# A change to a kernel

A Trainium2 kernel in raw Bass. Each change is traced through the code before it is run; then its result is given, and at the end why.

## The inputs

The reference program's inputs, by name, type and shape:

~~~text
x: float32 [16, 512, 640]
ctx_2048: float32 [16, 512, 1024]
L0_xattn_to_q_w: float32 [640, 640]
L0_xattn_to_k_w: float32 [1024, 640]
L0_xattn_to_v_w: float32 [1024, 640]
L0_xattn_to_k_object_w: float32 [1024, 640]
L0_xattn_to_v_object_w: float32 [1024, 640]
L0_xattn_to_k_others_w: float32 [1024, 640]
L0_xattn_to_v_others_w: float32 [1024, 640]
L0_xattn_to_k_ip_w: float32 [1024, 640]
L0_xattn_to_v_ip_w: float32 [1024, 640]
L0_xattn_to_out_w: float32 [640, 640]
L0_xattn_to_out_b: float32 [640]
~~~

## The kernel

This version passes the check below. Parts that the changes do not touch are left out, as marked.

~~~python
import math
from collections import namedtuple
from contextlib import ExitStack
import concourse.bass as bass
from concourse import mybir
ALU = mybir.AluOpType
ACT = mybir.ActivationFunctionType
AX_X = mybir.AxisListType.X
F32 = mybir.dt.float32
F32R = mybir.dt.float32r
BATCH = 16
TOK = 512
CH = 640
CTX = 1024
HD = 32
P = 128
QC = CH // P
CC = CTX // P
HPU = P // HD
N_TXT, N_OBJ, N_OTH = 77, 4, 4
SMALL = N_TXT + N_OBJ + N_OTH
# ... lines 22 to 24 left out
HI, LO = 0, 1
PASSES = ((HI, HI), (HI, LO), (LO, HI))
IPN = TOK - SMALL + 1
REST_B = BATCH // 2
REST_N = REST_B * REST
TXT_BATCHES = ((0, 5), (5, 10), (10, 13), (13, 16))
TXT_ROWS = ((0, 384), (384, 768), (768, 1024), (1024, 1232))
TXT = len(TXT_BATCHES)
V_TXT = (2, 3, 0, 1)
RUNS = TXT + BATCH
# ... lines 35 to 41 stand in the diff
A11, A12, S4, A22, S1, S2, S3 = range(OPS)
B11, B21, B22, T4, T1, T2, T3 = range(OPS)
PRODUCT_ORDER = (0, 5, 6, 4, 1, 3, 2)
# ... lines 45 to 53 left out
HR = 9
PR = 8
STEPS = 8
QT = TOK // P
KT = TOK // P
PAIRS = HPU * QT // 2
ITEMS = HPU * KT
DUOS = ITEMS // 2
ROWS_S = 3 * HD
TURN = 2 * GROUPS * HPU
ROWS_ST = ROWS_S + 2 * GROUPS
BLOCKS = ((HI, HI), (LO, HI), (HI, LO))
IP = GROUPS - 1
PARTS = ((0, HPU // 2), (HPU // 2, HPU))
PAIRS_UPTO = [2 * to for _, to in PARTS]
PRODUCTS = QC * len(PASSES)
# ... lines 70 to 73 left out
X_EARLY = 3
Y_LAG = 9
Y_SLOT = 5
# ... lines 77 to 89 stand in the diff
PeOps = namedtuple("PeOps", "queries scores rest")
ActOps = namedtuple("ActOps", "rows rest")
DveOps = namedtuple("DveOps", "set_rows keep_queries rows rest")
def attention(nc, d):
    def sem(name):
        return nc.alloc_semaphore(name)
    def at(name, shape, dt, offset):
        return nc.alloc_sbuf_tensor_at(name, shape, dt, offset=offset)
    def size(shape):
        return 4 * math.prod(shape[1:])
# ... lines 100 to 103 left out
    def above(name, shape, dt):
        nonlocal low
        low += size(shape)
        return at(name, shape, dt, low - size(shape))
    pack, values_shape = [P, HPU, TOK], [P, KT, P]
    top, low = nc.sbuf_usable_end // P * P, -(-nc.sbuf_base // P) * P
# ... lines 110 to 122 left out
    q_second, k_second = below("qpack1", pack, F32R), below("kpack1", pack, F32R)
    from_second_packs = top
    qpack = [q_first, q_second] + [below(f"qpack{r}", pack, F32R) for r in range(2, QKR)]
# ... lines 126 to 136 stand in the diff
    st_ps = nc.alloc_psum_tensor("st_ps", [P, 2, 512], F32)
    om_ps = nc.alloc_psum_tensor("om_ps", [P, 2, 512], F32)
    o_ps, m_ps = om_ps[:, 0, :], om_ps[:, 1, :]
    const_in = sem("const_in")
# ... lines 141 to 144 left out
    x_read = sem("x_read")
    rows_in, rows_set = sem("rows_in"), sem("rows_set")
    q_acc, q_hi, q_lo = sem("q_acc"), sem("q_hi"), sem("q_lo")
# ... lines 148 to 153 stand in the diff
    row_max = sem("row_max")
    sm_sub = sem("sm_sub")
    sm_exp = sem("sm_exp")
# ... lines 157 to 197 left out
    def sync_ops(sp):
# ... lines 199 to 217 left out
        def pack_queries(u):
            r = u % QKR
            if u >= QKR:
                sp.wait_ge(st_done, DUOS * (u - QKR + 1))
            sp.wait_ge(q_lo, u + 1)
            for n, (part, _) in enumerate(BLOCKS):
                sp.dma_start(qpack[r][n * HD:(n + 1) * HD, :, :].bitcast(F32), q_out[:, part, :].bitcast(F32)).then_inc(q_packed[r], 16)
# ... lines 225 to 253 left out
                sp.dma_start(output_rows(w), d["xT"][b, rows, :]).then_inc(res_last[w - LAST], 16)
        def first_values():
            load_values(0)
# ... lines 257 to 264 stand in the diff
            sp.dma_start(small_rows, d["group_rows"]).then_inc(rows_in, 16)
        def slot(w):
            if w <= TAIL and unit(w - Y_SLOT):
# ... lines 268 to 277 left out
            if w == TAIL + 1:
                load_residual(w - Y_SLOT + 2)
            if w == TAIL + 2:
# ... lines 281 to 288 stand in the diff
                load_residual(w - Y_SLOT + 1)
            if w == TAIL + 1:
                store_output(w - Y_SLOT + 1)
# ... lines 292 to 305 left out
            sp.wait_ge(y_last, 16 * QC)
        return SyncOps(load_rows, pack_keys, pack_queries, first_values, first_lse, rest)
# ... lines 308 to 314 stand in the diff
        def split_wo(c):
            pool.wait_ge(wo_in[c], 16)
            nc.gpsimd.tensor_copy(wo[:, HI, c, :], wo_raw[:, c, :]).then_inc(w_hi, 1)
            pool.wait_ge(w_hi, c + 1)
            nc.gpsimd.tensor_tensor(wo[:, LO, c, :], wo_raw[:, c, :], wo[:, HI, c, :].bitcast(F32),
                                    ALU.subtract).then_inc(w_lo, 1)
        def split_x(m, c):
            pool.wait_ge(x_in[c], 16 * (m // QC))
            nc.gpsimd.tensor_copy(xs[:, HI, c, :], x_raw[:, c, :]).then_inc(x_hi, 1)
            pool.wait_ge(x_hi, m - QC + c + 1)
            nc.gpsimd.tensor_tensor(xs[:, LO, c, :], x_raw[:, c, :], xs[:, HI, c, :].bitcast(F32),
                                    ALU.subtract).then_inc(x_lo, 1)
        def less_max(u, h):
# ... lines 328 to 330 left out
            nc.gpsimd.tensor_tensor(txt, txt, over_keys(m_txt, N_TXT), ALU.add).then_inc(sm_sub, 1)
            nc.gpsimd.tensor_tensor(two, two, over_keys(m_two, N_OBJ), ALU.add).then_inc(sm_sub, 1)
# ... lines 333 to 355 left out
    def pe_ops(pe):
        def scores(u, p):
# ... lines 358 to 363 left out
            for z in range(2):
                t = t0 + z
                last = nc.tensor.matmul(s_ps[:, n % 2, z, :], qpack[r][0:ROWS_S, j, t * P:(t + 1) * P],
                                        kpack[r][0:ROWS_S, j, :], start=True, stop=True)
            last.then_inc(s_done, 1)
        def scores_t(u, duo):
# ... lines 370 to 380 left out
            for z in range(2):
                kt, j = (2 * duo + z) // HPU, (2 * duo + z) % HPU
                last = nc.tensor.matmul(transposed(u, duo)[:, z, :], kpack[r][0:ROWS_ST, j, kt * P:(kt + 1) * P],
                                        qpack[r][0:ROWS_ST, j, :], start=True, stop=True)
            last.then_inc(st_done, 1)
        def values(u, kt):
# ... lines 387 to 392 left out
            for j in range(HPU):
                last = nc.tensor.matmul(o_ps[j * HD:(j + 1) * HD, :], vt[r][:, kt, j * HD:(j + 1) * HD],
                                        probs[:, (ITEMS * u + HPU * kt + j) % PR, :], start=(kt == 0), stop=(kt == KT - 1))
            last.then_inc(pv_done, 1)
        def queries(u, products):
# ... lines 398 to 403 stand in the diff
            for n in products:
                c, (pw, px) = n // len(PASSES), PASSES[n % len(PASSES)]
                if u > 0 and u % QC == 0 and n % len(PASSES) == 0:
                    pe.wait_ge(x_lo, u - QC + c + 1)
                last = nc.tensor.matmul(m_ps[:, :], wq[:, pw, c, cols], xs[:, px, c, :], start=(n == 0),
                                        stop=(n == PRODUCTS - 1))
                if u % QC == QC - 1 and n % len(PASSES) == len(PASSES) - 1 and c < QC - 1:
                    last.then_inc(x_read, 1)
            if products[-1] == PRODUCTS - 1:
                last.then_inc(q_acc, 1)
        def output(w, products):
            if products[0] == 0:
                if w == 0:
                    pe.wait_ge(w_lo, QC)
                if unit(w + Y_LAG - 1):
                    pe.wait_ge(q_lo, w + Y_LAG)
                elif w > 0:
                    pe.wait_ge(y_added, w)
            cols = slice(w % QC * P, (w % QC + 1) * P)
            for n in products:
# ... lines 424 to 426 left out
                last = nc.tensor.matmul(m_ps[:, :], wo[:, pw, z, cols], heads[:, (w // QC * QC + z) % HR, po, :],
                                        start=(n == 0), stop=(n == PRODUCTS - 1))
            if products[-1] == PRODUCTS - 1:
                last.then_inc(y_done, 1)
        def output_chunk(w, z):
            pe.wait_ge(o_lo, LAST + z + 1)
            if z == 0:
                if w < LAST + 2:
                    pe.wait_ge(s_exp, PAIRS * UNITS)
# ... lines 436 to 442 left out
        def output_last(w):
            pe.wait_ge(o_lo, UNITS)
            for n, (pw, po) in enumerate(PASSES):
# ... lines 446 to 451 stand in the diff
            if k in q_at:
                if unit(w + 4):
                    queries(w + 4, range(*q_at[k]))
# ... lines 455 to 461 stand in the diff
                    values(w - 1, 2)
                    values(w - 1, 3)
# ... lines 464 to 469 stand in the diff
                    scores(u, p)
                products_at(w, k, Q_BEHIND_FIRST if alone else Q_BEHIND, Y_BEHIND)
# ... lines 472 to 495 left out
        return PeOps(queries, scores, rest)
    def act_ops(act):
# ... lines 498 to 503 stand in the diff
            at = (ITEMS * u + x) % PR
            nc.scalar.activation(probs[:, at:at + 2, :], transposed(u, duo), ACT.Exp).then_inc(p_done, 1)
        def ip_sums(u, p):
            j, t0, n, r = p // 2, 2 * (p % 2), PAIRS * u + p, u % VR
            act.wait_ge(s_max, 2 * (n + 1))
            for z in range(2):
                t = t0 + z
                last = nc.scalar.activation(s_ps[:, n % 2, z, SMALL:TOK], s_ps[:, n % 2, z, SMALL:TOK], ACT.Exp,
                                            bias=negmax[:, r, IP, j, t:t + 1],
                                            accum_out=sums[:, r, IP, j, t:t + 1])
            last.then_inc(s_exp, 1)
        def small_exp(u, h):
            act.wait_ge(sm_sub, 4 * u + 2 * (h + 1))
            part = small[:, QT * PARTS[h][0]:QT * PARTS[h][1], :]
            nc.scalar.activation(part, part, ACT.Exp).then_inc(sm_exp, 1)
# ... lines 519 to 551 left out
    def dve_ops(dve):
# ... lines 553 to 580 left out
        def neg_lse(u):
            hi, lo = (neglse2[:, :, part, :, :].rearrange("p t g j -> p g j t") for part in (HI, LO))
            dve.wait_ge(ln_done, u + 1)
            nc.vector.tensor_tensor(neglse[:, :, :, :], negmax[:, u % VR, :, :, :], logs[:, :, :, :],
                                    ALU.subtract).then_inc(lse_step, 1)
            dve.wait_ge(lse_step, 3 * u + 1)
            nc.vector.tensor_copy(hi, neglse[:, :, :, :]).then_inc(lse_step, 1)
            dve.wait_ge(lse_step, 3 * u + 2)
            nc.vector.tensor_tensor(lo, neglse[:, :, :, :], hi.bitcast(F32), ALU.subtract).then_inc(lse_step, 1)
# ... lines 590 to 594 left out
        def keep_queries(u):
            dve.wait_ge(q_acc, u + 1)
            if u > 0:
                dve.wait_ge(q_packed[(u - 1) % QKR], 16 * len(BLOCKS) * use(u - 1, QKR))
            nc.vector.tensor_scalar(q_out[:, HI, :], m_ps[:, :], SCALE, None, ALU.mult).then_inc(q_hi, 1)
            dve.wait_ge(q_hi, u + 1)
# ... lines 601 to 606 stand in the diff
                dve.wait_ge(y_done, (u - HR) // QC * QC + QC)
            nc.vector.tensor_copy(heads[:, u % HR, HI, :], o_ps[:, :]).then_inc(o_hi, 1)
        def heads_lo(u):
            dve.wait_ge(o_hi, u + 1)
            nc.vector.tensor_tensor(heads[:, u % HR, LO, :], o_ps[:, :], heads[:, u % HR, HI, :].bitcast(F32),
                                    ALU.subtract).then_inc(o_lo, 1)
        def add_output(w):
            if w == 0:
                dve.wait_ge(const_in, 16)
# ... lines 616 to 623 left out
        def slot(w):
            for k in range(STEPS):
# ... lines 626 to 632 left out
                if k == 0:
                    if unit(w + 1):
                        small_sums(w + 1, 1)
                    if w > LAST + Y_SLOT:
                        add_output(w - Y_SLOT - 1)
                if k == 1 and unit(w + 2):
                    small_max(w + 2, 0)
# ... lines 640 to 645 stand in the diff
                        turn_lse(w + 1)
                    if w < LATE and unit(w - Y_SLOT):
                        add_output(w - Y_SLOT + max(w - TAIL, 0))
# ... lines 649 to 652 left out
        def first_rows(m, k):
# ... lines 654 to 661 left out
            if k in (2, 5) and unit(m - 2):
                small_max(m - 2, k // 5)
# ... lines 664 to 675 stand in the diff
    wq, wq_raw, xs, x_raw = att.wq, att.wq_raw, att.xs, att.x_raw
    v_ps, k_ps, t_ps = att.s_ps, att.st_ps, att.om_ps
    def sem(name):
        return nc.alloc_semaphore(name)
    def at(name, shape, dt, offset):
        return nc.alloc_sbuf_tensor_at(name, shape, dt, offset=offset)
    def size(*shape):
        return 4 * math.prod(shape)
    def both(name, shape, offset):
# ... lines 685 to 701 stand in the diff
    w_small = [at(f"w_small{h}", [P, CC, CH], F32, in_halves + h * size(CC, CH)) for h in range(2)]
    in_c_small = in_halves + 2 * size(CC, CH)
    c_small = at("c_small", [P, CC, 2 * N_SM], F32, in_c_small)
    s_rows = at("s_rows", [P, CH], F32, in_c_small + size(CC, 2 * N_SM))
    eye = at("eye", [P, P], F32, in_c_small + size(CC, 2 * N_SM) + size(CH))
    assert in_c_small + size(CC, 2 * N_SM) + size(CH) + size(P) <= end
# ... lines 708 to 715 stand in the diff
    a21 = at("a21_raw", [P, CC2, CH2], F32, in_parts)
# ... lines 717 to 725 stand in the diff
    c_in = [[sem(f"c_in{b}_{n}") for n in range(CC)] for b in range(2)]
    half_in = [sem(f"half_in{h}") for h in range(2)]
# ... lines 728 to 733 left out
    piece_hi, piece_lo = sem("piece_hi"), sem("piece_lo")
    a_sum, t_sum = sem("a_sum"), sem("t_sum")
    k_acc, k_hi, k_lo, k_fill = sem("k_acc"), sem("k_hi"), sem("k_lo"), sem("k_fill")
    v_acc, v_sb = sem("v_acc"), sem("v_sb")
    g_acc, g_first, g_add, g_whole = sem("g_acc"), sem("g_first"), sem("g_add"), sem("g_whole")
    s_acc, s_sb = sem("s_acc"), sem("s_sb")
    t_done, ks_hi, ks_lo = sem("t_done"), sem("ks_hi"), sem("ks_lo")
# ... lines 741 to 746 stand in the diff
        return first - first % 2, last + last % 2
    K_LOAD = list(range(TXT)) + [TXT + 2 + b for b in range(BATCH)]
    V_LOAD = {2: 2, 3: 3, 0: TXT, 1: TXT + 1}
# ... lines 750 to 756 left out
    def width(run):
        if is_txt(run):
            first, last = txt_tokens(run)
# ... lines 760 to 770 left out
    def k_cols(run):
        if not is_txt(run):
            return SM, 1, IPN - 1
        return 0, k_from(run) % 2, (TXT_BATCHES[run][1] - TXT_BATCHES[run][0]) * N_TXT
    def tiles(run):
        v0, v1 = TXT_ROWS[run]
# ... lines 777 to 782 stand in the diff
        v_all += len(tiles(run))
    def tile_pair(g):
# ... lines 785 to 801 left out
    ORDER = []
    for run in range(TXT):
        ORDER += [("k", run, m) for m in range(QC)]
        ORDER += {1: [("s", 0, 0)], 2: [("s", 1, 0)], 3: [("t", 0, 0)]}.get(run, [])
    for run in V_TXT:
        ORDER += [("v", run, t) for t in range(len(tiles(run)))]
# ... lines 808 to 814 stand in the diff
        at, n = ORDER.index(first), 0
        for i, count in enumerate(counts):
            SPLITS.setdefault(ORDER[at + i], []).extend((kind, which, n + z) for z in range(count))
            n += count
    SPLITS[ORDER[0]] = [(kind, which, n) for n in range(CC) for kind, which in (("w", "k_txt"), ("c", 0))]
# ... lines 820 to 829 left out
    for part in range(len(OP_PARTS)):
        SPLITS.setdefault(("v", 1, part), []).append(("o", 0, part))
    for g in range(TILE_PAIRS - 1):
        SUMS[("g", g, 0)] = ("o", g + 1)
        for part in range(len(OP_PARTS)):
            SPLITS.setdefault(("g", g, part), []).append(("o", g + 1, part))
    for n in range(CC):
        SPLITS.setdefault(("g", n + 4, 4), []).append(("w", "k_ip", n))
# ... lines 838 to 858 stand in the diff
        return v_ps[:, (v_base[run] + t) % 2, half, :]
    def k_place(run, m):
        if run == 0 and m >= 2:
            return (t_ps[:, 0, :], t_ps[:, 1, :], v_ps[:, 1, 0, :])[m - 2]
        return k_ps[:, (k_base(run) + m) % 2, :]
    def sync_part(sp):
        def load_c(load, n):
            run, b = LOAD_RUN[load], buffer(load)
            rows = slice(n * P, (n + 1) * P)
            if n == 0:
                if 2 <= load < TXT:
                    sp.wait_ge(k_acc, k_base(load - 1))
                elif TXT <= load < TXT + 2:
                    sp.wait_ge(v_acc, v_base[V_TXT[load - TXT + 1]])
                elif TXT + 2 <= load < TXT + 4:
                    sp.wait_ge(g_acc, OPS * (TILE_PAIRS - 1 + load - TXT - 2))
                elif load >= TXT + 4:
                    sp.wait_ge(k_acc, k_base(run - 1))
# ... lines 877 to 883 stand in the diff
                sp.dma_start(w_small[h][:, n, z * S_COLS:(z + 1) * S_COLS],
                             d[f"{part}_{g}"][n * P:(n + 1) * P, cols]).then_inc(half_in[h], 16)
# ... lines 886 to 892 left out
        def load_pair(g):
            if g >= 2:
                sp.wait_ge(piece_lo, split_upto(*(("o", g - 2, part) for part in range(len(OP_PARTS)))))
            for h, (src, first, rows) in enumerate(tile_pair(g)):
                sp.dma_start(pair[g % 2][:, h, :, :, 0:rows].rearrange("p a n t -> p (a n) t"),
                             src[:, first:first + rows].rearrange("(n p) t -> p n t", p=P)).then_inc(pair_in[g % 2], 16)
# ... lines 899 to 911 left out
        for n in range(CC):
            load_w("v_txt", n)
        for n in range(CC):
# ... lines 915 to 921 stand in the diff
        load_quarter(w_ops_raw[:, LO, A12, :, :], 1, 0)
        for n in range(CC):
# ... lines 924 to 933 left out
        for b in range(2):
            for n in range(CC):
                load_c(K_LOAD[TXT + b], n)
        load_c_small()
# ... lines 938 to 943 stand in the diff
            if b == 5:
                sp.wait_ge(s_acc, 4)
# ... lines 946 to 949 left out
        first = att.sync_ops(sp)
        for r in range(2):
# ... lines 952 to 971 stand in the diff
                act.wait_ge(wq_in[n], 16)
                nc.scalar.activation(wq[:, HI, n, :], wq_raw[:, n, :], ACT.Copy).then_inc(piece_hi, 1)
            elif kind == "x":
                act.wait_ge(x_in[n], 16)
# ... lines 976 to 982 stand in the diff
                nc.scalar.activation(c[b][:, HI, n, 0:wd], c_raw[b][:, LO, n, 0:wd], ACT.Copy).then_inc(piece_hi, 1)
            elif kind == "a":
                act.wait_ge(a_sum, 4)
                nc.scalar.activation(w_ops[:, HI, which, :, :], w_ops_raw[:, LO, which, :, :], ACT.Copy).then_inc(piece_hi, 1)
            else:
                (i0, i1), rows = OP_PARTS[n], pair_rows(which)
                if n == 0:
                    slot_free(act, which)
                    act.wait_ge(pair_in[which % 2], 32 * (which // 2 + 1))
                    raw = pair[which % 2][:, 0, :, :, 0:rows]
                elif n == 1:
                    raw = pair[which % 2][:, 1, 1:2, :, 0:rows]
                else:
                    act.wait_ge(t_sum, 4 * (which + 1))
                    raw = ops_raw[which % 2][:, LO, i0:i1, :, 0:rows]
                nc.scalar.activation(ops[which % 2][:, HI, i0:i1, :, 0:rows], raw, ACT.Copy).then_inc(piece_hi, 1)
        def keep_k(run, m):
            k0, (to, at, n) = k_base(run) + m, k_cols(run)
            act.wait_ge(k_acc, k0 + 1)
# ... lines 1002 to 1008 stand in the diff
            act.wait_ge(k_lo, k0 + 1)
            if not is_txt(run):
                act.wait_ge(k_fill, k0 - k_base(TXT) + 1)
            for part in (HI, LO):
# ... lines 1013 to 1019 left out
                nc.scalar.dma_start(dst, src.bitcast(F32)).then_inc(k_stored[k0 % KR], 16)
# ... lines 1021 to 1097 left out
        first = att.act_ops(act)
        for i, step in enumerate(ORDER):
# ... lines 1100 to 1102 left out
            if i > 0:
                store(ORDER[i - 1])
            if step in FIRST_EXP:
# ... lines 1106 to 1111 stand in the diff
            if kind == "q":
                hi, lo, raw = wq[:, HI, n, :], wq[:, LO, n, :], wq_raw[:, n, :]
# ... lines 1114 to 1120 stand in the diff
            elif kind == "a":
                hi, lo, raw = w_ops[:, HI, which, :, :], w_ops[:, LO, which, :, :], w_ops_raw[:, LO, which, :, :]
            else:
                (i0, i1), rows, r = OP_PARTS[n], pair_rows(which), which % 2
                hi, lo = ops[r][:, HI, i0:i1, :, 0:rows], ops[r][:, LO, i0:i1, :, 0:rows]
                raw = (pair[r][:, 0, :, :, 0:rows], pair[r][:, 1, 1:2, :, 0:rows], ops_raw[r][:, LO, i0:i1, :, 0:rows])[n]
            nc.vector.tensor_tensor(lo, raw, hi.bitcast(F32), ALU.subtract).then_inc(piece_lo, 1)
        def weight_sums():
# ... lines 1129 to 1131 left out
            nc.vector.tensor_tensor(s3, a11, a21[:, :, :], ALU.subtract).then_inc(a_sum, 1)
            dve.wait_ge(a_sum, 1)
            nc.vector.tensor_tensor(s2, s1, a11, ALU.subtract).then_inc(a_sum, 1)
            dve.wait_ge(a_sum, 3)
            nc.vector.tensor_tensor(s4, a12, s2, ALU.subtract).then_inc(a_sum, 1)
# ... lines 1137 to 1155 left out
        def keep_pair(g, n):
# ... lines 1157 to 1173 left out
            elif n == 5:
                dve.wait_ge(v_stored[r], 16 * len(range(r, v_all, 2)) + 32 * len(range(r, g, 2)))
                nc.vector.tensor_tensor(v_out[0:rows, r, 0, CH2:CH], pair_bank(g, A22), u2, ALU.add).then_inc(g_add, 1)
            elif n == 6:
                nc.vector.tensor_tensor(v_out[0:rows, r, 1, 0:CH2], pair_bank(g, S4), u2, ALU.add).then_inc(g_add, 1)
        def keep_t():
            dve.wait_ge(ks_hi, 2)
            nc.vector.tensor_tensor(k_small[:, LO, 0:4, :].rearrange("p m t -> p (m t)"), t_ps[:, 0, :],
                                    k_small[:, HI, 0:4, :].rearrange("p m t -> p (m t)").bitcast(F32),
                                    ALU.subtract).then_inc(ks_lo, 1)
            nc.vector.tensor_tensor(k_small[:, LO, 4, :], t_ps[:, 1, 0:P], k_small[:, HI, 4, :].bitcast(F32),
                                    ALU.subtract).then_inc(ks_lo, 1)
        first = att.dve_ops(dve)
        for step in ORDER:
            kind, a, b = step
            if step in SUMS:
                if SUMS[step][0] == "a":
                    weight_sums()
                else:
# ... lines 1193 to 1214 stand in the diff
            pool.wait_ge(k_hi, k0 + 1)
            src = k_small[:, :, m, :].rearrange("p a (g t) -> p a g t", g=2)[:, :, :, b * N_OBJ:(b + 1) * N_OBJ]
            nc.gpsimd.tensor_copy(k_out[:, k0 % KR, :, 0:SM].rearrange("p a (g t) -> p a g t", g=2), src).then_inc(k_fill, 1)
# ... lines 1218 to 1224 stand in the diff
                    first.copy_rows(2)
# ... lines 1226 to 1233 stand in the diff
                pe.wait_ge(piece_lo, split_upto(("c", 0, q)))
                for m in range(QC):
                    for z, (pw, px) in enumerate(PASSES):
                        last = nc.tensor.matmul(k_place(0, m)[:, 0:k_width(0)], w0[:, pw, q, m * P:(m + 1) * P],
                                                c[0][:, px, q, 0:k_width(0)], start=(q == 0 and z == 0),
                                                stop=(q == CC - 1 and z == len(PASSES) - 1))
                    if q == CC - 1:
                        last.then_inc(k_acc, 1)
        first = att.pe_ops(pe)
        def first_scores(n):
            if n == 0:
                pe.wait_ge(g_add, 5 * TILE_PAIRS)
                pe.wait_ge(g_whole, TILE_PAIRS)
            first.scores(n // PAIRS, n % PAIRS)
        def k_block(run, m):
            k0, n, name, b = k_base(run) + m, k_width(run), "k_txt" if is_txt(run) else "k_ip", buffer(K_LOAD[run])
# ... lines 1250 to 1253 left out
                pe.wait_ge(g_whole, TILE_PAIRS - 1)
            pe.wait_ge(k_lo, k0 - 1 if k0 >= QC + 2 else 2)
            for q in range(CC):
# ... lines 1257 to 1263 stand in the diff
                    last.then_inc(k_acc, 1)
                if (run, m, q) in FIRST_S:
                    first_scores(FIRST_S[(run, m, q)])
        def v_tile(run, t):
            v0, (a, rows), b = v_base[run] + t, tiles(run)[t], buffer(V_LOAD[run])
            if t == 0:
                pe.wait_ge(piece_lo, split_upto(("c", V_LOAD[run], CC - 1), ("w", "v_txt", CC - 1)))
            if v0 == 1:
                pe.wait_ge(k_lo, QC)
            elif v0 >= 2:
                pe.wait_ge(v_sb, v0 - 1)
            for half in range(2):
                for q in range(CC):
                    for z, (px, pw) in enumerate(PASSES):
                        last = nc.tensor.matmul(v_place(run, t, half)[0:rows, 0:CH2], c[b][:, px, q, a:a + rows],
# ... lines 1279 to 1281 left out
        def product(g, n):
# ... lines 1283 to 1304 left out
            for q in range(CC2):
                for z, (px, pw) in enumerate(PASSES):
                    last = nc.tensor.matmul(pair_bank(g, i), ops[r][:, px, i, q, 0:rows], w_ops[:, pw, i, q, :],
# ... lines 1308 to 1310 left out
        def small(n):
# ... lines 1312 to 1315 left out
            else:
                pe.wait_ge(ks_lo, 2)
            pe.wait_ge(half_in[h], 32 * CC * (n // 2 + 1))
            for q in range(CC):
                for g in range(2):
                    last = nc.tensor.matmul(t_ps[g * N_SM:(g + 1) * N_SM, h, 0:S_COLS],
# ... lines 1322 to 1324 left out
            last.then_inc(s_acc, 1)
        def small_transposes():
            pe.wait_ge(eye_in, 16)
            pe.wait_ge(s_sb, 2)
            for m in range(QC):
                last = nc.tensor.transpose(t_ps[:, m // 4, m % 4 * P:(m % 4 + 1) * P], s_rows[:, m * P:(m + 1) * P], eye[:, :])
            last.then_inc(t_done, 1)
        for kind, a, b in ORDER:
            if kind == "k" and a == 0:
# ... lines 1334 to 1347 stand in the diff
            elif kind == "g":
                product(a, b)
            elif kind == "s":
                small(a)
# ... lines 1352 to 1358 stand in the diff
    with ExitStack() as ctx:
        block = ctx.enter_context(nc.Block())
# ... lines 1361 to 1386 left out
def kernel(**inputs):
# ... lines 1388 to 1391 left out
    x, context = _np.asarray(inputs["x"]), _np.asarray(inputs["ctx_2048"])
    host = {"xT": x.transpose(0, 2, 1), "ctxT": context.transpose(0, 2, 1)}
    by_channel = context.transpose(2, 0, 1)
    at = 0
# ... lines 1396 to 1403 left out
    rows = _np.zeros((2 * GROUPS, TOK), _np.float32)
# ... lines 1405 to 1413 left out
    d["kT"] = nc.dram_tensor("kT", (BATCH, 2, CH, TOK), F32, kind="Internal").ap()
# ... lines 1415 to 1421 left out
~~~

## The check

Each version is built for the chip and then run in the instruction-level simulator with its race detector on. The run must end, and the outputs must be finite and agree with the reference within bounds. A version can fail by a data race, a semaphore race, a deadlock, NaN or inf, wrong values, a read of memory that it has not written, or a refusal by the build. The simulator fills memory that was never written with NaN and refuses most reads of bytes that still belong to an earlier tile.

## Change 1, to the kernel above

~~~diff
--- before.py
+++ after.py
@@ -35,7 +35,8 @@
 S_COLS = CH // 2
 N_SM = BATCH * N_OBJ
 SM = N_OBJ + N_OTH
-KR = 5
+KR = 4
+DEFER = 3
 K_COLS = SM + IPN
 CH2, CC2 = CH // 2, CC // 2
 OPS = 7
@@ -77,13 +78,16 @@
 Y_AHEAD = {1: (0, 4), 2: (5, 10), 3: (10, 13)}
 Y_BEHIND = {1: (4, 5), 3: (13, 15)}
 FIRST = 4
+LATE_KEYS = {0: {1: (0, 8), 2: (8, 16), 3: (16, 24)}, 1: {0: (0, 6), 1: (6, 12), 2: (12, 18), 3: (18, 24)},
+             2: {0: (0, 6), 1: (6, 12), 2: (12, 18), 3: (18, 24)}}
 LAST = UNITS - QC
 LATE = UNITS - 2
 TAIL = UNITS - FIRST
 Y_LATE = {0: [(LAST, 0)], 1: [(LAST, 1)], 2: [(LAST + 1, 0)], 3: [(LAST + 1, 1)], 4: [(UNITS - 1, 0), (UNITS - 1, 1)], 5: [(LAST, 2)], 6: [(LAST + 1, 2)], 7: [(UNITS - 1, 2)]}
 Y_LAST = {3: [(LAST, 3)], 5: [(LAST + 1, 3)], 7: [(UNITS - 1, 3)]}
 Attention = namedtuple("Attention", "sync_ops pool_ops pe_ops act_ops dve_ops wq wq_raw xs x_raw s_ps st_ps om_ps "
-                                    "from_second_packs from_values")
+                                    "from_second_packs from_values from_late_weights from_late_context small_stored")
+LateKeys = namedtuple("LateKeys", "weights context staging k_stored k_fill")
 Projections = namedtuple("Projections", "sync scalar vector gpsimd tensor")
 SyncOps = namedtuple("SyncOps", "load_rows pack_keys pack_queries first_values first_lse rest")
 PoolOps = namedtuple("PoolOps", "copy_rows less_max rest")
@@ -126,11 +130,13 @@
     k_early = [k_first, k_second] + [below(f"kpack{r}", pack, F32R) for r in range(2, QKR - 1)]
     vt = [below(f"vt{r}", values_shape, F32) for r in range(VR)]
     from_values = top
+    probs = above("probs", [P, PR, TOK], F32)
     kpack = k_early + [above(f"kpack{QKR - 1}", pack, F32R)]
+    from_late_weights = low + size([P, FIRST - 1, 2, TOK])
+    heads = above("heads", [P, HR, 2, TOK], F32R)
+    from_late_context = low
     wo_raw = at("wo_raw", [P, QC, CH], F32, low + QC * CH * 4)
     wo = above("wo", [P, 2, QC, CH], F32R)
-    probs = above("probs", [P, PR, TOK], F32)
-    heads = above("heads", [P, HR, 2, TOK], F32R)
     out = above("out", [P, OR, TOK], F32)
     bias = above("bias", [P, QC], F32)
     s_ps = nc.alloc_psum_tensor("s_ps", [P, 2, 2, 512], F32)
@@ -148,6 +154,8 @@
     q_packed = [sem(f"q_packed{r}") for r in range(QKR)]
     k_packed = [sem(f"k_packed{r}") for r in range(QKR)]
     v_in = [sem(f"v_in{r}") for r in range(VR)]
+    late_acc, late_hi, late_lo = sem("late_acc"), sem("late_hi"), sem("late_lo")
+    late_stored, small_stored = sem("late_stored"), sem("small_stored")
     s_done = sem("s_done")
     s_max = sem("s_max")
     s_exp = sem("s_exp")
@@ -257,8 +265,16 @@
             load_values(1)
         def first_lse():
             pack_lse(0)
+        def store_late(j):
+            m = QC - DEFER + j
+            sp.wait_ge(late_lo, j + 1)
+            for part in (HI, LO):
+                sp.dma_start(d["kT"][BATCH - 1, part, m * P:(m + 1) * P, SMALL:TOK],
+                             d["late"].staging[:, part, :].bitcast(F32)).then_inc(late_stored, 16)
+        def load_bias():
+            sp.wait_ge(late_stored, 32 * DEFER)
+            sp.dma_start(bias[:, :], d["bias"]).then_inc(const_in, 16)
         def load_wo():
-            sp.dma_start(bias[:, :], d["bias"]).then_inc(const_in, 16)
             for c in range(QC):
                 sp.dma_start(wo_raw[:, c, :], d["wo"][c * P:(c + 1) * P, :]).then_inc(wo_in[c], 16)
         def load_rows():
@@ -281,8 +297,12 @@
                 store_output(LAST - 1)
             if unit(w + 1):
                 pack_lse(w + 1)
-            if w == 2:
+            if w < DEFER:
+                store_late(w)
+            if w == DEFER - 1:
                 load_wo()
+            if w == DEFER:
+                load_bias()
             if w <= TAIL and unit(w - Y_SLOT):
                 store_output(w - Y_SLOT)
             if w == TAIL:
@@ -308,7 +328,7 @@
     def pool_ops(pool):
         def copy_rows(r):
             pool.wait_ge(rows_set, r)
-            pool.wait_ge(sm_sub, 4 if r < FIRST - 1 else 4 * (FIRST - 2))
+            pool.wait_ge(sm_sub, 4 * (FIRST - 2))
             nc.gpsimd.tensor_copy(kpack[r][ROWS_S:ROWS_ST, :, :],
                                   kpack[0][ROWS_S:ROWS_ST, :, :].bitcast(F32)).then_inc(rows_set, 1)
             pool.wait_ge(rows_set, r + 1)
@@ -398,6 +418,8 @@
             if products[0] == 0:
                 if unit(u - Y_LAG):
                     pe.wait_ge(y_added, u - Y_LAG + 1)
+                elif FIRST <= u < FIRST + DEFER:
+                    pe.wait_ge(late_lo, u - FIRST + 1)
                 elif u > 0:
                     pe.wait_ge(q_lo, u)
             cols = slice(u % QC * P, (u % QC + 1) * P)
@@ -446,6 +468,16 @@
                 last = nc.tensor.matmul(product_bank(w), wo[:, pw, QC - 1, (w - LAST) * P:(w - LAST + 1) * P],
                                         heads[:, (UNITS - 1) % HR, po, :], start=False, stop=(n == len(PASSES) - 1))
             last.then_inc(y_done, 1)
+        def late_keys(j, products):
+            m, keys = QC - DEFER + j, d["late"]
+            if products[0] == 0:
+                pe.wait_ge(q_lo, FIRST + j)
+            for n in products:
+                q, (pw, px) = n // len(PASSES), PASSES[n % len(PASSES)]
+                last = nc.tensor.matmul(m_ps[:, 0:IPN], keys.weights[:, m, pw, q, :], keys.context[:, px, q, :],
+                                        start=(n == 0), stop=(n == CC * len(PASSES) - 1))
+            if products[-1] == CC * len(PASSES) - 1:
+                last.then_inc(late_acc, 1)
         def products_at(w, k, q_at, y_at):
             if k in y_at and unit(w - Y_SLOT):
                 output(w - Y_SLOT + max(w - TAIL, 0), range(*y_at[k]))
@@ -455,7 +487,7 @@
                 else:
                     output(w - Y_SLOT + 1 + w - TAIL, range(*q_at[k]))
         def slot(w):
-            alone = w < Y_SLOT and (w + 4) % QC > 0
+            alone = DEFER <= w < Y_SLOT
             for k in range(STEPS):
                 scores_t(w, k)
                 if k == 0 and w > 0:
@@ -464,6 +496,8 @@
                 if k == 4:
                     values(w, 0)
                     values(w, 1)
+                if w < DEFER and k in LATE_KEYS[w]:
+                    late_keys(w, range(*LATE_KEYS[w][k]))
                 products_at(w, k, Q_AHEAD_FIRST if alone else Q_AHEAD, Y_AHEAD)
                 u, p = pair_at(w, k + 1)
                 if unit(u):
@@ -498,6 +532,12 @@
         def prob(u, duo):
             x = 2 * duo
             act.wait_ge(st_done, DUOS * u + duo + 1)
+            if (u, duo) == (0, 0):
+                act.wait_ge(small_stored, 32 * DEFER)
+                act.wait_ge(d["late"].k_fill, QC * BATCH - DEFER)
+            if (u, duo) == (0, 1):
+                for r in range(KR):
+                    act.wait_ge(d["late"].k_stored[r], 32 * len(range(r, QC * RUNS - DEFER, KR)))
             kt_done = KT * u + (x + 1 - PR) // HPU + 1
             if kt_done > 0:
                 act.wait_ge(pv_done, kt_done)
@@ -601,6 +641,15 @@
             nc.vector.scalar_tensor_tensor(out=q_out[:, LO, :], in0=m_ps[:, :], scalar=SCALE,
                                            in1=q_out[:, HI, :].bitcast(F32), op0=ALU.mult,
                                            op1=ALU.subtract).then_inc(q_lo, 1)
+        def keep_late(j):
+            staging = d["late"].staging
+            dve.wait_ge(late_acc, j + 1)
+            if j > 0:
+                dve.wait_ge(late_stored, 32 * j)
+            nc.vector.tensor_copy(staging[:, HI, :], m_ps[:, 1:IPN]).then_inc(late_hi, 1)
+            dve.wait_ge(late_hi, j + 1)
+            nc.vector.tensor_tensor(staging[:, LO, :], m_ps[:, 1:IPN], staging[:, HI, :].bitcast(F32),
+                                    ALU.subtract).then_inc(late_lo, 1)
         def heads_hi(u):
             dve.wait_ge(pv_done, KT * (u + 1))
             if u >= HR:
@@ -640,6 +689,8 @@
                 if k == 2 and unit(w - 1):
                     heads_hi(w - 1)
                     heads_lo(w - 1)
+                if k == 4 and w < DEFER:
+                    keep_late(w)
                 if k == 4:
                     if unit(w + 1):
                         neg_lse(w + 1)
@@ -664,12 +715,11 @@
             if k == 4 and unit(m - 2):
                 small_sums(m - 2, 0)
         def rest():
-            keep_queries(FIRST - 1)
             for w in range(UNITS + Y_SLOT + 1):
                 slot(w)
         return DveOps(set_rows, keep_queries, first_rows, rest)
     return Attention(sync_ops, pool_ops, pe_ops, act_ops, dve_ops, wq, wq_raw, xs, x_raw, s_ps, st_ps, om_ps,
-                     from_second_packs, from_values)
+                     from_second_packs, from_values, from_late_weights, from_late_context, small_stored)
 def project_context(nc, d):
     d["kT_txt"] = nc.dram_tensor("kT_txt", (2, CH, BATCH * N_TXT), F32, kind="Internal").ap()
     att = d["attention"] = attention(nc, d)
@@ -685,17 +735,22 @@
         return at(name, shape, F32R, offset), at(f"{name}_raw", shape, F32, offset)
     base, end = -(-nc.sbuf_base // P) * P, nc.sbuf_usable_end // P * P
     w_size, c_size, ops_size = size(2, CC, CH), size(2, CC, IPN), size(2, OPS, CC2, P)
-    in_w2 = base
-    in_c0 = in_w2 + w_size
-    in_k_out = in_c0 + c_size
-    in_k_small = in_k_out + -(-size(KR, 2, K_COLS) // P) * P
-    in_c1 = in_k_small + size(2, QC, 2 * N_SM)
+    pair_size, k_small_size = size(2, 2, CC2, P), size(2, QC, 2 * N_SM)
+    in_k_small = base
+    in_k_out = base + -(-k_small_size // (8 * P)) * 8 * P
+    in_w2 = att.from_late_weights - size(QC - DEFER, 2, CC, P)
+    in_c0 = att.from_late_context
+    in_c1 = in_c0 + ops_size
     in_top = in_c1 + c_size
-    assert in_top <= att.from_second_packs and in_c1 <= att.from_values
+    in_late = in_c0 + c_size
+    assert in_k_out + size(KR, 2, K_COLS) <= in_w2 and in_w2 + w_size <= in_c0
+    assert in_top <= att.from_second_packs and in_c1 <= att.from_values and in_late + size(2, IPN - 1) <= att.from_values
     w2, w2_raw = both("w_split2", [P, 2, CC, CH], in_w2)
+    w_ip, w_ip_raw = both("w_split_ip", [P, QC, 2, CC, P], in_w2)
     c0, c0_raw = both("ctx_split0", [P, 2, CC, IPN], in_c0)
     c1, c1_raw = both("ctx_split1", [P, 2, CC, IPN], in_c1)
     k_out = at("k_out", [P, KR, 2, K_COLS], F32R, in_k_out)
+    k_late = at("k_late", [P, 2, IPN - 1], F32R, in_late)
     k_small = at("k_small", [P, 2, QC, 2 * N_SM], F32R, in_k_small)
     w0, w0_raw = both("w_split0", [P, 2, CC, CH], in_top)
     in_halves = in_top + w_size
@@ -708,8 +763,7 @@
     ops0, ops0_raw = both("tok_ops0", [P, 2, OPS, CC2, P], in_c0)
     ops1, ops1_raw = both("tok_ops1", [P, 2, OPS, CC2, P], in_c1)
     ops, ops_raw = (ops0, ops1), (ops0_raw, ops1_raw)
-    pair_size = size(2, 2, CC2, P)
-    in_pair0, in_pair1 = in_c0 + ops_size, in_c1 + ops_size
+    in_pair0, in_pair1 = in_k_out, in_c1 + ops_size
     pair = [at("tok_pair0", [P, 2, 2, CC2, P], F32, in_pair0), at("tok_pair1", [P, 2, 2, CC2, P], F32, in_pair1)]
     in_parts = in_pair0 + pair_size
     x_part, u2_part, u3_part = (at(name, [P, CH2], F32, in_parts + i * size(CH2)) for i, name in enumerate(("x_part", "u2_part", "u3_part")))
@@ -717,9 +771,9 @@
     v_out = at("v_out", [P, 2, 2, CH], F32, in_pair1 + pair_size)
     in_w_ops = end - size(2, OPS, CC2, CH2)
     w_ops, w_ops_raw = both("w_ops", [P, 2, OPS, CC2, CH2], in_w_ops)
-    assert in_parts + max(3 * size(CH2), size(CC2, CH2)) <= in_k_small
+    assert in_parts + max(3 * size(CH2), size(CC2, CH2)) <= in_w2
     assert in_pair1 + pair_size + size(2, 2, CH) <= in_w_ops
-    w, w_raw = {"k_txt": w0, "v_txt": w2, "k_ip": w2}, {"k_txt": w0_raw, "v_txt": w2_raw, "k_ip": w2_raw}
+    w, w_raw = {"k_txt": w0, "v_txt": w2}, {"k_txt": w0_raw, "v_txt": w2_raw}
     c, c_raw = (c0, c1), (c0_raw, c1_raw)
     w0_in, w2_in = ([sem(f"w{i}_in{n}") for n in range(CC)] for i in (0, 2))
     w_in, w_landed = {"k_txt": w0_in, "v_txt": w2_in, "k_ip": w2_in}, {"k_txt": 16, "v_txt": 16, "k_ip": 32}
@@ -741,6 +795,7 @@
     k_stored = [sem(f"k_stored{r}") for r in range(KR)]
     v_stored = [sem(f"v_stored{r}") for r in range(2)]
     sv_stored = sem("sv_stored")
+    d["late"] = LateKeys(w_ip, c0, k_late, k_stored, k_fill)
     def txt_tokens(run):
         (b0, b1), (v0, v1) = TXT_BATCHES[run], TXT_ROWS[run]
         first, last = min(b0 * N_TXT, v0), max(b1 * N_TXT, v1)
@@ -777,6 +832,11 @@
         return [(a + v0 - txt_tokens(run)[0], n) for a, n in v_tiles(v1 - v0)]
     def k_base(run):
         return run * QC
+    K_ALL = k_base(RUNS) - DEFER
+    def k_slots(run):
+        return range(QC if run < RUNS - 1 else QC - DEFER)
+    def stored_upto(r, blocks):
+        return 32 * len(range(r, blocks, KR))
     v_base, v_all = {}, 0
     for run in V_TXT:
         v_base[run] = v_all
@@ -808,7 +868,7 @@
     for g in range(TILE_PAIRS):
         ORDER += [("g", g, n) for n in range(OPS)]
     for run in range(TXT, RUNS):
-        ORDER += [("k", run, m) for m in range(QC)]
+        ORDER += [("k", run, m) for m in k_slots(run)]
         ORDER += {TXT + 1: [("s", 2, 0)], TXT + 2: [("s", 3, 0)]}.get(run, [])
     SPLITS, SUMS = {}, {}
     def spread(kind, which, first, counts):
@@ -838,21 +898,27 @@
     spread("c", K_LOAD[TXT], ("g", TILE_PAIRS - 1, 3), (2, 2, 2, 2))
     for run in range(TXT + 1, RUNS):
         spread("c", K_LOAD[run], ("k", run - 1, 1), (2, 2, 2, 2))
+    def sooner(back, m):
+        i = m - back * QC - DEFER
+        return RUNS + i // QC, i % QC
     for n in range(QC):
-        SPLITS.setdefault(("k", RUNS - 3, n), []).extend((("q", 0, n), ("x", 0, n)))
+        SPLITS.setdefault(("k", *sooner(3, n)), []).extend((("q", 0, n), ("x", 0, n)))
     NUMBER = {piece: n for n, piece in enumerate(piece for step in ORDER for piece in SPLITS.get(step, ()))}
     def split_upto(*pieces):
         return 1 + max(NUMBER[piece] for piece in pieces)
-    FIRST_S = {at: n for n, at in enumerate(
-        [(RUNS - 2, *x) for x in ((2, 1), (2, 4), (2, 7), (3, 2), (3, 5), (4, 0), (4, 3), (4, 6))]
-        + [(RUNS - 1, *x) for x in ((1, 3), (1, 5), (1, 7), (2, 2), (2, 5), (2, 7), (3, 3), (3, 7), (4, 3), (4, 7))])}
-    FIRST_EXP = {("k", RUNS - 2, 1): (0, 2), ("k", RUNS - 2, 2): (2, 4), ("k", RUNS - 2, 3): (4, 7), ("k", RUNS - 2, 4): (7, 8),
-                 ("k", RUNS - 1, 0): (8, 10), ("k", RUNS - 1, 1): (10, 13), ("k", RUNS - 1, 2): (13, 15),
-                 ("k", RUNS - 1, 3): (15, 17), ("k", RUNS - 1, 4): (17, 18)}
-    FIRST_MAX = {("k", RUNS - 2, 1): (0, 3), ("k", RUNS - 2, 2): (3, 5), ("k", RUNS - 2, 3): (5, 8),
-                 ("k", RUNS - 1, 0): (8, 11), ("k", RUNS - 1, 1): (11, 14),
-                 ("k", RUNS - 1, 2): (14, 16), ("k", RUNS - 1, 3): (16, 18)}
-    FIRST_LESS = {(RUNS - 2, 3): (0, 0), (RUNS - 2, 4): (0, 1), (RUNS - 1, 1): (1, 0), (RUNS - 1, 2): (1, 1)}
+    FIRST_S = {(*sooner(back, m), q): n for n, (back, m, q) in enumerate(
+        [(2, *x) for x in ((2, 1), (2, 4), (2, 7), (3, 2), (3, 5), (4, 0), (4, 3), (4, 6))]
+        + [(1, *x) for x in ((1, 3), (1, 5), (1, 7), (2, 2), (2, 5), (2, 7), (3, 3), (3, 7))])}
+    FIRST_EXP = {("k", *sooner(2, 1)): (0, 2), ("k", *sooner(2, 2)): (2, 4), ("k", *sooner(2, 3)): (4, 7), ("k", *sooner(2, 4)): (7, 8),
+                 ("k", *sooner(1, 0)): (8, 10), ("k", *sooner(1, 1)): (10, 13), ("k", *sooner(1, 2)): (13, 15),
+                 ("k", *sooner(1, 3)): (15, 16)}
+    FIRST_MAX = {("k", *sooner(2, 1)): (0, 3), ("k", *sooner(2, 2)): (3, 5), ("k", *sooner(2, 3)): (5, 8),
+                 ("k", *sooner(1, 0)): (8, 11), ("k", *sooner(1, 1)): (11, 14),
+                 ("k", *sooner(1, 2)): (14, 16)}
+    FIRST_LESS = {sooner(2, 3): (0, 0), sooner(2, 4): (0, 1), sooner(1, 1): (1, 0), sooner(1, 2): (1, 1)}
+    FIRST_Q = {sooner(2, 0): 0, sooner(2, 2): 1, sooner(1, 1): 2}
+    FIRST_KEPT = {("k", *sooner(2, 0)): 0, ("k", *sooner(2, 2)): 1, ("k", *sooner(1, 0)): 2}
+    FIRST_LAST = range(PAIRS * 2, PAIRS * 2 + 2)
     def first_step(n):
         return (n + PAIRS + STEPS - 2) // STEPS, (n + PAIRS + STEPS - 2) % STEPS
     def v_place(run, t, half):
@@ -877,7 +943,19 @@
             src = d["ctxT_txt"][rows, slice(*txt_tokens(run))] if is_txt(run) else d["ctxT"][run - TXT, rows, TOK - IPN:TOK]
             sp.dma_start(c_raw[b][:, LO, n, 0:width(run)], src).then_inc(c_in[b][n], 16)
         def load_w(name, n):
-            sp.dma_start(w_raw[name][:, LO, n, :], d[name][n * P:(n + 1) * P, :]).then_inc(w_in[name][n], 16)
+            rows = d[name][n * P:(n + 1) * P, :]
+            if name == "k_ip":
+                sp.dma_start(w_ip_raw[:, :, LO, n, :], rows.rearrange("p (m c) -> p m c", c=P)).then_inc(w_in[name][n], 16)
+            else:
+                sp.dma_start(w_raw[name][:, LO, n, :], rows).then_inc(w_in[name][n], 16)
+        def store_late_small():
+            sp.wait_ge(ks_lo, 2)
+            cols = slice((BATCH - 1) * N_OBJ, BATCH * N_OBJ)
+            for m in range(QC - DEFER, QC):
+                for part in (HI, LO):
+                    sp.dma_start(d["kT"][BATCH - 1, part, m * P:(m + 1) * P, N_TXT:SMALL].rearrange("p (g t) -> p g t", g=2),
+                                 k_small[:, part, m, :].rearrange("p (g t) -> p g t", g=2)[:, :, cols].bitcast(F32))\
+                        .then_inc(att.small_stored, 16)
         def load_halves(part, h, n):
             cols = slice(h * S_COLS, (h + 1) * S_COLS)
             for z, g in enumerate(("obj", "oth")):
@@ -915,7 +993,7 @@
             load_c(3, n)
         sp.wait_ge(t_done, 1)
         for r in range(KR):
-            sp.wait_ge(k_stored[r], 32 * TXT)
+            sp.wait_ge(k_stored[r], stored_upto(r, k_base(TXT)))
         load_quarter(w_ops_raw[:, LO, A11, :, :], 0, 0)
         load_quarter(a21[:, :, :], 0, 1)
         load_quarter(w_ops_raw[:, LO, A22, :, :], 1, 1)
@@ -938,6 +1016,7 @@
         for h in range(2):
             for n in range(CC):
                 load_halves("v", h, n)
+        store_late_small()
         for b in range(2, BATCH - 1):
             for n in range(CC):
                 load_c(K_LOAD[TXT + b], n)
@@ -952,20 +1031,20 @@
             sp.wait_ge(v_stored[r], 16 * len(range(r, v_all, 2)) + 32 * len(range(r, TILE_PAIRS, 2)))
         first.load_rows()
         for r in range(KR):
-            sp.wait_ge(k_stored[r], 32 * (TXT + 1))
+            sp.wait_ge(k_stored[r], stored_upto(r, k_base(TXT + 1)))
         first.pack_keys(0)
         first.pack_keys(1)
+        first.pack_queries(0)
+        first.pack_queries(1)
         for n in range(CC):
             load_c(K_LOAD[RUNS - 1], n)
-        first.pack_queries(0)
-        first.pack_queries(1)
         sp.wait_ge(k_acc, k_base(RUNS - 1))
-        first.first_values()
         first.pack_keys(2)
         first.pack_queries(2)
+        first.first_values()
         first.first_lse()
         for r in range(KR):
-            sp.wait_ge(k_stored[r], 32 * RUNS)
+            sp.wait_ge(k_stored[r], stored_upto(r, K_ALL))
     def scalar_part(act):
         def split_hi(kind, which, n):
             if kind == "q":
@@ -976,7 +1055,10 @@
                 nc.scalar.activation(xs[:, HI, n, :], x_raw[:, n, :], ACT.Copy).then_inc(piece_hi, 1)
             elif kind == "w":
                 act.wait_ge(w_in[which][n], w_landed[which])
-                nc.scalar.activation(w[which][:, HI, n, :], w_raw[which][:, LO, n, :], ACT.Copy).then_inc(piece_hi, 1)
+                if which == "k_ip":
+                    nc.scalar.activation(w_ip[:, :, HI, n, :], w_ip_raw[:, :, LO, n, :], ACT.Copy).then_inc(piece_hi, 1)
+                else:
+                    nc.scalar.activation(w[which][:, HI, n, :], w_raw[which][:, LO, n, :], ACT.Copy).then_inc(piece_hi, 1)
             elif kind == "c":
                 b, wd = buffer(which), width(LOAD_RUN[which])
                 act.wait_ge(c_in[b][n], landed(which))
@@ -1002,7 +1084,7 @@
             if run == TXT and m == 0:
                 act.wait_ge(g_add, 5 * TILE_PAIRS)
             if k0 >= KR:
-                act.wait_ge(k_stored[k0 % KR], 32 * (k0 // KR))
+                act.wait_ge(k_stored[k0 % KR], stored_upto(k0 % KR, k0))
             nc.scalar.activation(k_out[:, k0 % KR, HI, to:to + n], k_place(run, m)[:, at:at + n], ACT.Copy).then_inc(k_hi, 1)
         def store_k(run, m):
             k0, rows = k_base(run) + m, slice(m * P, (m + 1) * P)
@@ -1106,6 +1188,8 @@
                 for n in range(*FIRST_EXP[step]):
                     first.rows(*first_step(n))
         store(ORDER[-1])
+        for n in FIRST_LAST:
+            first.rows(*first_step(n))
     def vector_part(dve):
         def split_lo(kind, which, n):
             dve.wait_ge(piece_hi, NUMBER[(kind, which, n)] + 1)
@@ -1114,7 +1198,10 @@
             elif kind == "x":
                 hi, lo, raw = xs[:, HI, n, :], xs[:, LO, n, :], x_raw[:, n, :]
             elif kind == "w":
-                hi, lo, raw = w[which][:, HI, n, :], w[which][:, LO, n, :], w_raw[which][:, LO, n, :]
+                if which == "k_ip":
+                    hi, lo, raw = w_ip[:, :, HI, n, :], w_ip[:, :, LO, n, :], w_ip_raw[:, :, LO, n, :]
+                else:
+                    hi, lo, raw = w[which][:, HI, n, :], w[which][:, LO, n, :], w_raw[which][:, LO, n, :]
             elif kind == "c":
                 b, wd = buffer(which), width(LOAD_RUN[which])
                 hi, lo, raw = c[b][:, HI, n, 0:wd], c[b][:, LO, n, 0:wd], c_raw[b][:, LO, n, 0:wd]
@@ -1193,22 +1280,24 @@
                     token_sums(SUMS[step][1])
             for piece in SPLITS.get(step, ()):
                 split_lo(*piece)
-            if step == ("k", RUNS - 2, 0):
+            if FIRST_KEPT.get(step) == 0:
                 first.set_rows()
-                first.keep_queries(0)
-            if step == ("k", RUNS - 2, 2):
-                first.keep_queries(1)
+            if FIRST_KEPT.get(step, 2) < 2:
+                first.keep_queries(FIRST_KEPT[step])
             if kind == "k":
                 keep_k(a, b)
             elif kind == "t":
                 keep_t()
             elif kind == "g":
                 keep_pair(a, b)
-            if step == ("k", RUNS - 1, 0):
+            if FIRST_KEPT.get(step) == 2:
                 first.keep_queries(2)
             if step in FIRST_MAX:
                 for n in range(*FIRST_MAX[step]):
                     first.rows(*first_step(n))
+        first.keep_queries(FIRST - 1)
+        for n in FIRST_LAST:
+            first.rows(*first_step(n))
     def gpsimd_part(pool):
         def fill_small(run, m):
             k0, b = k_base(run) + m, run - TXT
@@ -1218,7 +1307,7 @@
         pool.wait_ge(ks_lo, 2)
         first = att.pool_ops(pool)
         for run in range(TXT, RUNS):
-            for m in range(QC):
+            for m in k_slots(run):
                 if (run, m) == (RUNS - 1, 0):
                     pool.wait_ge(k_acc, k_base(RUNS - 1))
                     first.copy_rows(1)
@@ -1226,8 +1315,8 @@
                 fill_small(run, m)
                 if (run, m) in FIRST_LESS:
                     first.less_max(*FIRST_LESS[(run, m)])
-        pool.wait_ge(k_acc, k_base(RUNS))
-        pool.wait_ge(k_fill, k_base(RUNS) - k_base(TXT))
+        pool.wait_ge(k_acc, K_ALL)
+        pool.wait_ge(k_fill, K_ALL - k_base(TXT))
     def tensor_part(pe):
         def k_first():
             for q in range(CC):
@@ -1257,7 +1346,8 @@
                 if m == 0:
                     pe.wait_ge(piece_lo, split_upto(("c", K_LOAD[run], q)))
                 for z, (pw, px) in enumerate(PASSES):
-                    last = nc.tensor.matmul(k_place(run, m)[:, 0:n], w[name][:, pw, q, m * P:(m + 1) * P],
+                    weights = w_ip[:, m, pw, q, :] if name == "k_ip" else w[name][:, pw, q, m * P:(m + 1) * P]
+                    last = nc.tensor.matmul(k_place(run, m)[:, 0:n], weights,
                                             c[b][:, px, q, a:a + n], start=(q == 0 and z == 0),
                                             stop=(q == CC - 1 and z == len(PASSES) - 1))
                 if q == CC - 1:
@@ -1334,14 +1424,11 @@
                 if b == 0:
                     k_first()
             elif kind == "k":
-                if (a, b) == (RUNS - 2, 0):
+                if FIRST_Q.get((a, b)) == 0:
                     pe.wait_ge(piece_lo, split_upto(("q", 0, QC - 1), ("x", 0, QC - 1)))
                     pe.wait_ge(s_sb, 4)
-                    first.queries(0, range(PRODUCTS))
-                if (a, b) == (RUNS - 2, 2):
-                    first.queries(1, range(PRODUCTS))
-                if (a, b) == (RUNS - 1, 1):
-                    first.queries(2, range(PRODUCTS))
+                if (a, b) in FIRST_Q:
+                    first.queries(FIRST_Q[a, b], range(PRODUCTS))
                 k_block(a, b)
             elif kind == "v":
                 v_tile(a, b)
@@ -1352,7 +1439,9 @@
             else:
                 small_transposes()
         first.queries(FIRST - 1, range(PRODUCTS))
-        pe.wait_ge(k_lo, k_base(RUNS))
+        for n in FIRST_LAST:
+            first_scores(n)
+        pe.wait_ge(k_lo, K_ALL)
     d["projections"] = Projections(sync_part, scalar_part, vector_part, gpsimd_part, tensor_part)
 def attend(nc, d):
     projections, att = d["projections"], d["attention"]
~~~

### Trace

1. Hunks in order.
- KR goes 5 to 4, DEFER = 3: `k_out` slots and `k_stored` indices.
- - LATE_KEYS added: slots 0..2, products 0..23.
- SBUF order becomes probs, kpack3, heads, wo, out, bias, with two marks.
- New semaphores late_acc, late_hi, late_lo, late_stored, small_stored.
- Sync: store_late, load_bias, load_wo at w == 2.
- Pool: copy_rows wait.
- PE: queries waits late_lo; late_keys; `alone`.
- ACT: prob gains waits.
- DVE: keep_late; keep_queries(3) moves.
- Projection: layout, w_ip, k_late, pair0 moved.
- ORDER loses three k blocks; FIRST_* shift through sooner.
- Sync loads and stores, ACT and DVE tails, Pool loop, PE tail.

2. Deferred work: RUNS = 20, last run 19, `k_slots(19)` = range(2). Deferred m = 2, 3, 4. K_ALL = 97. `sooner(2, 0)`: i = 0-10-3 = -13, -13//5 = -3, -13%5 = 2, giving (17, 2). sooner(2,4) = (18, 1). sooner(1, 0): i = -8, giving (18, 2). sooner(1,3) = (19, 0); sooner(1,4) = (19, 1). sooner(3, n): i = n-18, (16, 2) to (17, 1). Every shifted key exists in ORDER.

3. FIRST_S has 8 + 8 entries, n = 0..15, and FIRST_LAST = range(16, 18) supplies 16 and 17 when PAIRS = 4*4//2 = 8. FIRST_EXP ends at 16 and FIRST_MAX at 16. ACT and DVE then run rows for 16 and 17. Totals remain 18 on each engine. Is DVE stuck before PE's tail? PE's tail: queries(3), then first_scores(16, 17), then `pe.wait_ge(k_lo, K_ALL)`. DVE's tail: keep_queries(3), which waits q_acc 4, then rows. queries(3) waits q_lo 3 from keep_queries(2), placed at (18, 2). This order closes.

4. FIRST_Q[(19, 0-ish)]: sooner(1, 1): i = -7, (18, 3) for queries(2). keep_queries(2) on DVE stands after keep_k(18, 2), hence before keep_k(18, 3). PE runs queries(2) just before k_block(18, 3), whose predecessors are (18, 2). Thus DVE's wait for q_acc 3 comes after keep_k(18, 2) and before keep_k(18, 3). No cycle. keep_queries(0) comes before keep_k(17, 2), PE queries(0) before k_block(17, 2): consistent. keep_queries(2) waits q_packed[1] = 48; pack_queries(1) needs q_lo 2.

5. Sync order for that: `first.pack_queries(0)`, `first.pack_queries(1)` now precede load_c of run 19. Load 19's pieces are split in run 18's blocks 1..4 (`spread("c", K_LOAD[run], ("k", run - 1, 1)`). pack_queries(1) needs q_lo 2, from keep_queries(1) at sooner(2, 2) = (17, 4), before run 18. Before it come load_rows and `k_stored` upto k_base(5) = 25, pack_keys(0), pack_keys(1) reading batches 0, 1: batch 1 is run 5, stored by blocks 25..29. The old wait of 32*(TXT+1) covers runs up to 4 with KR = 5 per-run slots; stored_upto(r, 25) covers blocks 0..24, run 4 = batch 0. Since both packs presumably are units of batch 0 (four heads per 128 channels, QC = 5 units per batch), the bound matches: unit u uses batch u//QC. That closes with k_base(TXT + 1) = 25 covering 20..24.

6. Units of one batch matter for the deferred keys: batch 15, units 75..79. Their kT rows m = 2..4 are stored by store_late in slots 0..2 and read by pack_keys about 70 slots later on the same sync engine, after load_bias's `late_stored` 96 wait at w = 3. The small columns are covered by small_stored 96: `32 * DEFER` equals 3*2*16 = 96. ACT waits this at prob(0, 0). The txt columns come from kT_txt, not deferred.

7. Slot reuse for k_out with KR = 4: `act.wait_ge(k_stored[k0 % KR], stored_upto(k0 % KR, k0))`. At k0 = 4: len(range(0, 4, 4)) = 1, 32. At k0 = 96: 24, 768. Text blocks increment 32 too? store_k stores HI and LO for each block, 16 each, and the old count 32*(k0//KR) held for all. fill_small for Pool: does it write the SM columns of a slot before storage has drained? `pool.wait_ge(k_hi, k0 + 1)` follows ACT's store wait. Closed. prob's final check, stored_upto over 100-3 = 97 blocks, and k_fill 5*16-3 = 77, equal 97-20 = 77.

8. Late storage memory. QC*2*CC*P*4 = 5*2*8*128*4 = 40960 bytes, w_size = 2*8*640*4 = 40960, equal. w_ip is m-major with in_w2 = from_late_weights - 16384 bytes for m = 0, 1. So m = 2..4 begins at from_late_weights. That is low (after kpack3) + 3*2*512*4 = 12288, i.e. heads ring slots 3 onward. Heads slots 0..2 are written by heads_hi(0..2), in DVE slots 1..3. m = 0, 1 overlay the end of kpack3 and heads 0..2: from_late_weights - 16384 is 4096 bytes into kpack3's tail. kpack3 is pack of 4*512*4 = 8192 bytes. Weights m = 2..4 are 24576 bytes, reaching 36864 into heads = 9*4096 = 36864: exactly from_late_context. Heads slot h begins at 4096h: late weights m occupy heads slots 3..4 (8192 per m): m = 2 → slots 3, 4; m = 3 → 5, 6; m = 4 → 7, 8.

9. Who first writes those slots? heads_hi(3) is DVE slot 4, k = 2. late_keys(0) is done in slot 0 and DVE's keep_late(0) waits late_acc 1 in slot 0; all three done by slot 2. So heads 3.. is ordered by DVE's late_acc waits. Heads 0..2 overlie w_ip m = 0 and 1 (m = 0 at -16384+0..-8192 relative, i.e. starting 4096 before heads; m = 1 ends at 12288). Those were read through k_block(19, 1); ACT's keep_k(19, 1) waited k_acc, and DVE's keep_k(19, 1) waited ACT's k_hi. Closed.

10. Context c0 lies at from_late_context, size 2*8*428*4 = 27392 bytes, beneath wo, which is 2*5*640*4 = 25600, then out. in_late = in_c0 + 27392, in out's region, 856 fp32*4 = 3416 bytes. Load 19: K_LOAD[19] = TXT+2+15 = 21; buffer(21) presumably 21 % 2 = 1 or by parity. keys.context is c0. Run 4 load is 4+2 = 6, run 19 load is 21, odd. If buffer is load % 2, run 19 sits in c1, whereas `LateKeys(w_ip, c0, ...)` hands out c0. Lines defining `buffer` are left out, so this is not asserted as a fault: load 7's wait `OPS * (TILE_PAIRS - 1 + load - TXT - 2)` ties buffers to the pair parity, not to load parity alone, and an odd TILE_PAIRS puts load 6 in c1 and load 21 in c0. The suspicion stays open and weak.

11. `load_wo()` follows `store_late(2)`, which waits late_lo 3, so all late matmuls are finished. k_late spans c0's end to 3416 bytes further; `load_bias` waits late_stored 96, and a residual load for unit 0 can only come from w = 5. Its overlap with c1 is harmless: run 18's matmuls precede late_acc. keep_late reuse waits 32*j for j stores; each j issues two DMAs, 32. These close.

12. PE in slots 0..2: m_ps carries queries(3), late_keys(0), queries(4), late_keys(1), and so on. late_keys(j) waits q_lo 4 + j; queries(4 + j) waits late_lo j + 1. keep_late is at DVE step 4, and late products end at step 3. Does queries(4) fit after? `alone` is false for w < 3, so Q_BEHIND and Q_AHEAD apply (left out). DVE keep_queries(w + 4) must come after step 4; those lines are left out.

13. Low layout in bytes, relative to base, if nothing precedes probs: probs 0..16384, kpack3 16384..24576, heads 24576..61440. k_small 0..5120. k_out starts at 5120, 4*2*435*4 = 13920 bytes, ends 19040; in_w2 = 36864-16384 = 20480, so the assert holds. pair0 5120..13312, parts to 18432, below 20480. c0 at 61440 and c1 at 90112.

14. The overlay of probs on k_small and k_out is guarded by the new ACT waits: prob(0, 0) writes 0..4096 (k_small), prob(0, 1) onward follows all stores. But k_out slot 3 is 5120+3*3480 = 15560..19040, which also covers kpack3's first 2656 bytes. Who writes kpack3 first? SP's pack_keys(3) comes after `sp.wait_ge(k_stored[r], stored_upto(r, K_ALL))`: ordered. Pool's copy_rows(3) writes `kpack[r][ROWS_S:ROWS_ST, :, :]`, partitions from 96, all 8192 bytes.

15. Follow copy_rows(3). Only copy_rows(1) and (2) are called in gpsimd_part; the old line `4 if r < FIRST - 1 else 4 * (FIRST - 2)` shows r = 3 comes from rest, whose body is left out. The sm_sub value 8 equals the less_max work of units 0 and 1 only, so it sits naturally at rest's start. Its printed waits are rows_set 3 and sm_sub 8, both Pool's own, after `pool.wait_ge(k_acc, K_ALL)` and `pool.wait_ge(k_fill, K_ALL - k_base(TXT))`.

16. Is slot 3's last user finished then? Block 95 = (19, 0), 95 % 4 = 3. Its store DMA is issued by ACT after step (19, 1)'s keep_k, on `store(ORDER[i - 1])`, and signals k_stored[3]. k_fill 77 proves, besides Pool's own fills, that k_hi reached 97; ACT's wait for block 96 names k_stored[0], block 92. k_acc 97 proves k_lo 95 (`k0 - 1`), that is blocks up to 94, so even DVE's LO write of block 95 (17300..19040) is not proven done. Per the Trainium skill's DMA page, only the full completion semaphore shows a DMA's reads and writes finished. In the old layout kpack3 lay under w2, where k_acc was enough; the printed Pool lines gained no k_stored wait.

17. Others, briefly: the pool's copy_rows(1) wait of 8 is met, since all four less_max calls precede (19, 0). load_w for k_ip slices w_ip_raw as [P, 5, 128] against the rearranged rows, matching. store_late_small waits ks_lo 2, then reads k_small, guarded later by small_stored.

18. Weighing: counts, ring slots and PE ordering close. The outstanding fault is Pool's copy_rows(3) writing kpack3 over k_out slot 3 with block 95's LO write and its store unordered, which a race detector should report. It depends on where the unseen rest calls it. The forecast is a data race, with a pass if an unseen wait reaches k_stored.

Verdict before the run: it fails with a data race (chance of passing: 38 in 100).

### Result

The version failed with a data race.

~~~text
RaceCondition: Single-core race (core 0)
WRITE(kpack3_71) without proper synchronization with prior op READ(k_out_85) which is DVE instruction #700, but this WRITE is only synchronized with DVE instructions through #699.
Prior Instruction I-26032 : DVE TensorTensor wait:S[k_hi]>=96 out=[dt.float32r@k_out_85_set+3060:[[3488, 128], [1, 427]]] in=[dt.float32@st_ps_set+513:[[1024, 128], [1, 427]], dt.float32@k_out_85_set+2624:[[3488, 128], [1, 427]]] op=AluOpType.subtract  update:S[k_lo]++1
Current Instruction I-3015 :  PL TensorCopy wait:S[sm_sub]>=8 out=[dt.float32r@kpack3_71_set+196608:[[2048, 8], [1, 2048]]] in=[dt.float32@kpack0_62_set+196608:[[2048, 8], [1, 2048]]]  update:S[rows_set]++1
~~~

## Trying a fix

Steps 15 and 16 found it: DVE #700, waiting `k_hi` 96, is block 95's LO subtraction in slot 3; Pool's `kpack3` copy, waiting `sm_sub` 8, sees only #699. Pool needs the completed stores, which also cover the DMA reads. The end of `gpsimd_part` likely precedes that copy.

~~~diff
--- before.py
+++ after.py
@@ -1318,4 +1318,6 @@
         pool.wait_ge(k_acc, K_ALL)
         pool.wait_ge(k_fill, K_ALL - k_base(TXT))
+        for r in range(KR):
+            pool.wait_ge(k_stored[r], stored_upto(r, K_ALL))
     def tensor_part(pe):
         def k_first():
~~~

Block 95's store waits `k_lo` 96, so full `k_stored[3]` orders both the subtraction and the DMA reads before Pool's copy. The final counts are 800 for slot 0 and 768 for the others. ACT issues its last store before `FIRST_LAST`, and Pool has finished its fills by then, so no cycle appears. The remaining risk is a fault in the late slots that this race hid, such as the left-out `buffer` or step placement. Chance of passing: 72 in 100.

The patched version passed the check.

The message shows that Pool's copy had to come after DVE #700; it does not name the store's DMA. That the copy must also follow the store's reads comes from the code. The pass shows that the added waits are enough, and that the copy comes after the end of `gpsimd_part`, which the try only guessed with "likely". The patched version was not run on a chip. The patch cures the fault and keeps the whole change. By the trace's layout only slot 3 reaches `kpack3`, so the waits on the other three slots are more than this fault needs.

## Why change 1 failed

The rule is that a write must be ordered after every earlier access to its bytes, DMA reads included. The race detector's message applies it to DVE's read of `k_out`; the store's DMA reads of the same slot fall under it too. The same two Pool waits, for 100 and 80, stand in the passing kernel. There `kpack3` lay over `w_split2`, which PE has finished reading at `k_acc` 100. The architecture page of the Trainium skill calls unsynchronised access by two engines a real hazard, so a chip could store corrupt keys, though timing might hide it.

The trace in hindsight. Step 16 decided it, and the message confirms the `k_lo` gap it found. That the call to `copy_rows(3)` comes from rest was inferred from left-out lines.

False: step 10, "856 fp32*4 = 3416": 854. Step 13, "4*2*435*4 = 13920 bytes, ends 19040": K_COLS is 436, so 13952 and 19072. Step 14, "3*3480 = 15560..19040" and "first 2656 bytes": 3*3488, 15584..19072, 2688. Step 16, "17300..19040": the LO half of slot 3 is 17328..19072, and by the message's offset 3060 and count 427 DVE's write covers 17360..19068 of it. Step 5's "reading batches 0, 1" is wrong, both are batch 0, as that step itself ends.

Step 10's doubt over `c0` is settled for the simulator: the patched version keeps it and passes. Steps 11 and 12 rested partly on left-out lines. Step 12 also counts `queries(3)` in slots 0..2, but it runs in PE's tail before slot 0. Step 15's "both Pool's own" does not hold for all of `rows_set`: `copy_rows(1)` already waits for 1, so something before it, presumably DVE's left-out `set_rows`, raises the first.

To carry over. When a change moves buffers so that a new pair overlaps, list every earlier accessor of the shared bytes, the last DMA included, and check that each write of the new tenant to them is ordered after each one's completion, by its own wait or through another; a wait that sufficed for the old tenant may prove nothing about the new one.
